# A change to a kernel

A Trainium2 kernel in raw Bass. Each change is traced through the code before it is run; then its result is given, and at the end why.

## The inputs

The reference program's inputs, by name, type and shape:

~~~text
x: float32 [625, 768]
src: int32 [10000]
dst: int32 [10000]
edge_type_4: int32 [10000]
L0_gnn_W1: float32 [4, 768, 768]
L0_gnn_root1: float32 [768, 768]
L0_gnn_b1: float32 [768]
L0_gnn_W2: float32 [4, 768, 768]
L0_gnn_root2: float32 [768, 768]
L0_gnn_b2: float32 [768]
L0_gnn_W3: float32 [4, 768, 768]
L0_gnn_root3: float32 [768, 768]
L0_gnn_b3: float32 [768]
L1_gnn_W1: float32 [768, 768]
L1_gnn_b1: float32 [768]
L1_gnn_W2: float32 [768, 768]
L1_gnn_b2: float32 [768]
L2_gnn_W1: float32 [768, 1024]
L2_gnn_a_src1: float32 [4, 256]
L2_gnn_a_dst1: float32 [4, 256]
L2_gnn_b1: float32 [1024]
L2_gnn_g1: float32 [1024]
L2_gnn_be1: float32 [1024]
L2_gnn_Wr1: float32 [768, 1024]
L2_gnn_br1: float32 [1024]
L2_gnn_W2: float32 [1024, 768]
L2_gnn_a_src2: float32 [1, 768]
L2_gnn_a_dst2: float32 [1, 768]
L2_gnn_b2: float32 [768]
L2_gnn_g2: float32 [768]
L2_gnn_be2: float32 [768]
L2_gnn_Wr2: float32 [1024, 768]
L2_gnn_br2: float32 [768]
L3_gnn_W1: float32 [768, 768]
L3_gnn_a_src1: float32 [8, 96]
L3_gnn_a_dst1: float32 [8, 96]
L3_gnn_b1: float32 [768]
L3_gnn_W2: float32 [768, 768]
L3_gnn_a_src2: float32 [1, 768]
L3_gnn_a_dst2: float32 [1, 768]
L3_gnn_b2: float32 [768]
~~~

## The kernel

This version passes the check below. Parts that the changes do not touch are left out, as marked.

~~~python
from contextlib import ExitStack
import concourse.bass as bass
from concourse import mybir
F32 = mybir.dt.float32
F32R = mybir.dt.float32r
BF16 = mybir.dt.bfloat16
FP16 = mybir.dt.float16
I32 = mybir.dt.int32
I16 = mybir.dt.int16
ALU = mybir.AluOpType
ACT = mybir.ActivationFunctionType
AX = mybir.AxisListType
N = 625
D = 768
E = 10000
BP = 125
NB = N // BP
KC = D // 128
HW = 384
NREL = 4
RLAYERS = 3
ET = E // BP
PAIRS = 2
BUCKETS = PAIRS * NB
BLOCK_TILES = 88
GROUP = BLOCK_TILES // 2
# ... lines 27 to 32 left out
DIGITS = 7
GROUP_WORDS = -(-GROUP // DIGITS)
# ... lines 35 to 68 left out
        self.index = g.index + 1 if g else 0
# ... lines 70 to 142 left out
    for at in halves:
# ... lines 144 to 150 left out
class Memory:
    def __init__(self, nc):
        base = (nc.sbuf_base + 63) // 64 * 64
        def at(name, shape, dt, offset):
            return nc.alloc_sbuf_tensor_at(name, shape, dt, offset=base + offset)
# ... lines 156 to 164 left out
        al = ah + 50112
        ci = al + 50176
        h = ci + 6272
        bias = h + 6208
# ... lines 169 to 179 left out
        self.adj = [at(f"adjacency{r}", [128, NB, NC], F32R, al + (NREL - 1 - r) * 12544)
                    for r in range(NREL)]
# ... lines 182 to 184 left out
        self.bias0 = at("rgcn_bias", [128, RLAYERS, D], F32, bias)
        self.packed = at("packed_sums", [128, NB, NC], F32, ah + 25056)
        self.snapped = at("packed_snapped", [128, 2, NC], F32, ah + 37600)
        self.perm = at("slot_onehot", [128, 2, 128, BATCH], FP16, ah + 25056)
        self.goal = at("tile_onehot", [128, 2, 2, BLOCK_TILES, BATCH], FP16, ah + 29152)
        self.same = at("same_tile", [128, 2, BLOCK_TILES, BATCH], FP16, ah + 34784)
        self.iota_w = at("iota_wide", [128, 128, BATCH], FP16, ah + 37600)
# ... lines 192 to 194 left out
        self.oh_src = at("onehot_src", [128, BLOCK_TILES, BP + 1], BF16, al)
        self.oh_dst = at("onehot_dst", [128, OH_RING, NC], BF16, al + 22176)
        self.iota = at("iota", [128, N + 1], FP16, al + 34720)
        def edge(name, shape, dt, offset):
            return at(name, shape, dt, ci + offset)
        self.edges_i = edge("edges_int", [128, 3, ET], I32, 0)
        self.src_f = edge("src_f", [128, ET], F32, 960)
# ... lines 202 to 208 stand in the diff
        self.later = edge("bucket_after", [128, PAIRS * GROUP_WORDS * DIGITS], F32, 2656)
        self.word_f = edge("word_f", [128, 3 * GROUP_WORDS], F32, 3072)
        self.word_i = edge("tile_words", [128, 3 * GROUP_WORDS + 1], I32, 3168)
        self.tile_no = edge("tile_numbers", [128, PAIRS, GROUP_WORDS * DIGITS], F32, 3264)
        self.lower = edge("lower_buckets", [128, BUCKETS, BUCKETS], F32, 3680)
        self.sizes = edge("lower_sizes", [128, BUCKETS, BUCKETS], F32, 4096)
# ... lines 215 to 221 stand in the diff
        self.tile_f = edge("tile_f", [128, ET], F32, 7200)
        self.col_sums = edge("column_sums", [128, BUCKETS], BF16, 7520)
        self.key_h = edge("key_h", [128, ET], FP16, 8192)
        self.code_h = edge("code_h", [128, ET], FP16, 8352)
        self.slot_h = edge("slot_h", [128, ET], FP16, 8512)
        self.tile_h = edge("tile_h", [128, ET], FP16, 8672)
        self.local_f = edge("local_f", [128, ET], F32, 8832)
        self.s_odd = edge("sorted_odd", [128, BLOCK_TILES], F32, 9760)
        self.s_src = edge("sorted_src", [128, BLOCK_TILES], F32, 10112)
        self.s_val = edge("sorted_value", [128, BLOCK_TILES], F32, 10464)
        self.dst_pair = edge("dst_of_sweep", [128, 3, GROUP], F32, 11520)
        self.before = at("strictly_before", [128, BP], BF16, tail + 3072)
        self.init_rows = at("init_rows", [128, BP], BF16, tail + 3328)
        self.ones_b = at("ones_bf16", [128, 2], BF16, tail + 3584)
        self.degs = at("degrees", [128, NREL, NB], F32, tail)
        self.inv = at("inv_degrees", [128, NREL, NB], F32, tail + 96)
# ... lines 238 to 262 left out
        self.tiles = at("score_tiles", [128, 12, N], F32, ah + 56416)
# ... lines 264 to 275 left out
        self.al = at("al", [128, NB, 2 * HEADS3], F32, ah + 99008)
# ... lines 277 to 300 left out
        self.br1 = [at("br1_first", [128, HW], F32, h + 4096), at("br1_rest", [128, HID - HW], F32, bias + 6272)]
        self.max_scratch = at("max_scratch", [128, N], F32, bias + 6272)
def program(nc, x, src, dst, etype, weights, rgcn_bias, gcn_bias, vec, out):
    ctx = ExitStack()
    with ctx:
        nc.disable_value_cache = True
        mem = Memory(nc)
        ps = ctx.enter_context(nc.psum_tensor("psum", [128, 8 * 512], F32))
        def sem(name):
            return ctx.enter_context(nc.semaphore(name))
        consts_ready = sem("consts_ready")
        counts_cleared = sem("counts_cleared")
        edges_loaded = sem("edges_loaded")
# ... lines 314 to 319 stand in the diff
        ranked = sem("ranked")
        same_ready = sem("same_ready")
# ... lines 322 to 331 left out
        sweep_read = sem("sweep_read")
# ... lines 333 to 362 left out
        vchain = sem("vchain")
# ... lines 364 to 386 left out
        SWEEPS = 3
        READS = NB + 2
# ... lines 389 to 408 left out
        def turn_bank(q, banks):
            return banks[q % len(banks)]
# ... lines 411 to 416 stand in the diff
            for b in range(BATCHES):
                out += [("fill", b), ("perms", b)]
                if 0 <= b - 2 < NB:
                    out.append(("turn", b - 2))
                if 0 <= b - 4 < NB:
                    out.append(("lower", b - 4))
            out += [("weights", 0, RAW), ("sorted",)]
            for s in range(SWEEPS):
                for t in range(GROUP):
                    out.append(("tile", s, t))
                    if (s, t) in WEIGHTS_AFTER:
                        out.append(("weights",) + WEIGHTS_AFTER[s, t])
                    if t in ROOTS_AFTER[s]:
                        out.append(("root",) + roots.pop(0))
                    if s and t >= 14 and t % 5 == 4 and (t - 14) // 5 < NB:
                        out.append(("odd", s - 1, (t - 14) // 5))
                out.append(("sweep", s))
                if s < SWEEPS - 1:
                    out.append(("root",) + roots.pop(0))
# ... lines 436 to 511 left out
        def apart(q, h):
# ... lines 513 to 566 left out
        def _(sp):
            for i, v in enumerate((src, dst, etype)):
                sp.dma_start(mem.edges_i[0:BP, i, :], v.rearrange("(p t) -> p t", t=ET)).then_inc(edges_loaded, 16)
# ... lines 570 to 583 left out
            sp.wait_ge(over_read, 1 + 2 * NREL)
# ... lines 585 to 605 left out
        def _(pool):
            nc.gpsimd.iota(mem.iota[:, :], pattern=[[1, N + 1]], base=0, channel_multiplier=0,
                           allow_small_or_imprecise_dtypes=True)
            nc.gpsimd.memset(mem.ident[:, :], 0.0)
            nc.gpsimd.memset(mem.ones_b[:, :], 1.0)
            nc.gpsimd.memset(mem.before[:, :], 1.0).then_inc(consts_ready, 1)
            pool.wait_ge(consts_ready, 1)
            nc.gpsimd.affine_select(out=mem.ident[:, :], in_=mem.ident[:, :], compare_op=ALU.not_equal, fill=1.0,
# ... lines 614 to 619 stand in the diff
            nc.gpsimd.iota(mem.node[:, 0, :], pattern=[[BP, NB]], base=1, channel_multiplier=1,
                           allow_small_or_imprecise_dtypes=True)
            nc.gpsimd.iota(mem.node[:, 1, :], pattern=[[-BP, NB]], base=N, channel_multiplier=-1,
                           allow_small_or_imprecise_dtypes=True)
            nc.gpsimd.memset(mem.init_rows[0:2, :], -float(MIDDLE))
            nc.gpsimd.memset(mem.init_cols[0:2, :], 1.0).then_inc(consts_ready, 1)
            nc.gpsimd.iota(mem.tile_no[:, :, :], pattern=[[128 * GROUP, PAIRS], [128, GROUP_WORDS * DIGITS]], base=0,
                           channel_multiplier=0, allow_small_or_imprecise_dtypes=True)
            nc.gpsimd.memset(mem.lower[:, :, :], 128.0).then_inc(consts_ready, 1)
            pool.wait_ge(consts_ready, 4)
            nc.gpsimd.affine_select(out=mem.lower[:, :, :], in_=mem.lower[:, :, :], compare_op=ALU.is_gt, fill=0.0,
                                    base=0, pattern=[[1, BUCKETS], [-1, BUCKETS]], channel_multiplier=0
                                    ).then_inc(consts_ready, 1)
            pool.wait_ge(blocks_known, 1)
            nc.gpsimd.memset(mem.init_cols[0:1, :], float(BASE))
# ... lines 635 to 640 stand in the diff
                ins.then_inc(place_steps, 1)
                pool.wait_ge(place_steps, placed[0])
            def place_tiles():
                first, swap = mem.first, mem.swap[0:1, :]
                tiles, later = mem.tile_no[0:1, :, :].rearrange("p a b -> p (a b)"), mem.later[0:1, :]
                place = mem.place[0:1, :, :].rearrange("p a b -> p (a b)")
                words = [mem.word_f[0:1, i * GROUP_WORDS:(i + 1) * GROUP_WORDS] for i in range(3)]
                both = mem.word_f[0:1, 0:PAIRS * GROUP_WORDS]
                pool.wait_ge(sizes_ready, 1)
                nc.gpsimd.tensor_scalar(mem.word_i[0:1, 3 * GROUP_WORDS:], swap, float(GROUP * (BP + 1)), None, ALU.mult)
                place_step(nc.gpsimd.tensor_scalar(place, tiles, first[0:1, 1:2], None, ALU.is_ge))
                for b in range(2, BUCKETS):
                    place_step(nc.gpsimd.tensor_scalar(later, tiles, first[0:1, b:b + 1], float(1 - NB if b == NB else 1),
                                                       ALU.is_ge, ALU.mult))
                    place_step(nc.gpsimd.tensor_tensor(place, place, later, ALU.add))
                place_step(nc.gpsimd.tensor_copy(both, mem.place[0:1, :, DIGITS - 1]))
                for i in reversed(range(DIGITS - 1)):
                    place_step(nc.gpsimd.tensor_scalar(both, both, 8.0, None, ALU.mult))
                    place_step(nc.gpsimd.tensor_tensor(both, both, mem.place[0:1, :, i], ALU.add))
                place_step(nc.gpsimd.tensor_tensor(words[2], words[1], words[0], ALU.subtract))
                place_step(nc.gpsimd.tensor_scalar(words[2], words[2], swap, None, ALU.mult))
                place_step(nc.gpsimd.tensor_tensor(words[2], words[2], words[0], ALU.add))
# ... lines 663 to 778 left out
        def _(act):
# ... lines 780 to 789 left out
            def read_bank(m):
                nc.scalar.activation(mem.packed[0:BP, m, 0:512], bank(m), ACT.Copy).then_inc(sweep_read, 1)
            def read_tails(s):
                act.wait_ge(sweep_done, s + 1)
                act.wait_ge(decoded, s * PER_SWEEP)
                nc.scalar.activation(mem.packed[0:BP, 0:4, 512:NC],
                                     bank(5).rearrange("p (m n) -> p m n", m=4)[:, :, 0:TAIL], ACT.Copy
                                     ).then_inc(sweep_read, 1)
                nc.scalar.activation(mem.packed[0:BP, 4, 512:NC], bank(6, 0, TAIL), ACT.Copy).then_inc(sweep_read, 1)
            def read_odd(s, m):
                t = mem.snapped[0:BP, m % 2, :]
                act.wait_ge(sweep_read, s * READS + (m + 3 if s == SWEEPS - 1 else READS))
                nc.scalar.activation(t, mem.packed[0:BP, m, :], ACT.Copy, bias=SNAP, scale=1.0 / BASE
                                     ).then_inc(snapped, 1)
                act.wait_ge(snapped, s * NB + m + 1)
                if s < 2:
                    o = mem.cnt[0:BP, 2 * s + 1, m, :]
                else:
                    o = mem.odd[0:BP, m, :]
                nc.scalar.activation(o, t, ACT.Copy, bias=-SNAP).then_inc(odd_ready, 1)
# ... lines 810 to 813 left out
            def h_hi(i, m, u, scale=None):
                act.wait_ge(h_done, i + 1)
                p, slot = span(m), i % 2
                if scale is None:
                    nc.scalar.activation(mem.hh[0:p, slot, 0:HW], bank(ring_bank(u), 0, HW, p), ACT.Copy
                                         ).then_inc(h_hi_ready, 1)
                else:
                    nc.scalar.activation(mem.hh[0:p, slot, 0:HW], bank(ring_bank(u), 0, HW, p), ACT.Copy,
                                         scale=scale[0:p, m:m + 1]).then_inc(h_hi_ready, 1)
            def first_split(a, e):
                for c in range(a, e):
                    act.wait_ge(raw_loaded[c % RAW], 16 * (c // RAW + 1))
                    if c >= WRING:
# ... lines 827 to 832 stand in the diff
                if step[0] == "turn":
# ... lines 834 to 839 stand in the diff
                        first_split(*FIRST_SPLITS[step[1:]])
                    if last_sweep is not None:
                        for m in range(2, NB):
                            read_odd(last_sweep, m)
                        last_sweep = None
                elif step[0] == "sweep":
# ... lines 846 to 852 stand in the diff
                        read_odd(step[1], 1)
                        last_sweep = step[1]
            def counts_cast(r, m):
                act.wait_ge(decoded, (SWEEPS - 1) * PER_SWEEP + m + 1)
                p = span(m)
                nc.scalar.activation(mem.adj[r][0:p, m, :], mem.cnt[0:p, r, m, :], ACT.Identity,
                                     bias=mem.offset[0:p, r // 2:r // 2 + 1]).then_inc(adj_ready, 1)
# ... lines 860 to 870 stand in the diff
                if i == H_UNITS + 2:
                    act.wait_ge(gdeg_ready, 1)
                    nc.scalar.activation(mem.deg[0:BP, :], mem.deg[0:BP, :], ACT.Sqrt).then_inc(gsqrt_ready, 1)
            pre_order = list(PRE_SLOTS)
            def load_chunk(c):
# ... lines 876 to 878 left out
                if k == 0:
                    if n >= 2:
                        ends = [x for x, o in enumerate(PRE) if o[2] == LAYERS[o[0]].k - 1]
                        act.wait_ge(pre_used, ends[n - 2] + 1)
                    a, width = q.pieces[p]
                    for side in range(2):
                        act.dma_start(mem.pre_rows[:, n % 2, side, 0:width],
                                      vec[A_ROWS[i][side]][a:a + width].rearrange("(a n) -> a n", a=1)
                                      .to_broadcast([128, width])).then_inc(pre_rows_loaded[n % 2], 16)
# ... lines 888 to 892 left out
            act.wait_ge(over_read, 1 + 2 * NREL)
# ... lines 894 to 918 left out
            def norm(n, source, dest):
                def stage(m):
                    act.wait_ge(shift_ready[n], m + 1)
                    nc.scalar.activation(dest(m), source(m), ACT.Identity, bias=mem.shift[0:BP, m:m + 1],
                                         scale=mem.std[0:BP, m:m + 1]).then_inc(normed[n], 1)
# ... lines 924 to 949 left out
            def keep_row(h):
                act.wait_ge(row_sent, h + 1)
                a = row_col(Q0)
                nc.scalar.activation(kept_row(h), ps[0:BP, a:a + N], ACT.Copy, scale=1.0 - SLOPE).then_inc(row_kept, 1)
# ... lines 954 to 967 left out
            def source_exp(q, h, k):
                t = source_tile(q, h, k)
                act.wait_ge(tile_scored, scored(q, h, k))
                nc.scalar.activation(t, t, ACT.Exp, bias=mem.al_src2[0:BP, k, h:h + 1]).then_inc(tile_exp, 1)
# ... lines 972 to 982 left out
            def feature_product(q, loads={}):
                n = len(q.pieces)
                for g, bank_ in enumerate(q.banks[0:NB * n]):
# ... lines 986 to 1003 left out
                    if g == NB - 1:
                        act.wait_ge(al_turned, q.index + 1)
# ... lines 1006 to 1035 left out
            def out_scaled(q, u, dest):
                act.wait_ge(z_ready, (u if q.index == 0 else len(Q0.units) + u // 2) + 1)
# ... lines 1038 to 1044 left out
                nc.scalar.activation(dest, bank(q.out_bank(u), 0, width), ACT.Copy, scale=z).then_inc(part_read, 1)
# ... lines 1046 to 1128 left out
            def elu_exp(h):
# ... lines 1130 to 1136 left out
                if h < LAST:
                    nc.scalar.activation(strip(h), strip(h), ACT.Relu).then_inc(elu_pos, 1)
# ... lines 1139 to 1143 left out
            def head_read(h):
                act.wait_ge(z_ready, len(Q0.units) + NB + h + 1)
                for m in range(NB):
                    ins = nc.scalar.activation(strip(h)[:, m, :], head_out(h)[:, m, 0:C3], ACT.Copy,
                                               scale=mem.z[0:BP, m, h % 2:h % 2 + 1])
# ... lines 1149 to 1180 left out
        def _(dve):
            steps = [0]
            def link(ins):
                steps[0] += 1
                ins.then_inc(vchain, 1)
                dve.wait_ge(vchain, steps[0])
# ... lines 1187 to 1196 left out
                    ins.then_inc(xT_lo_ready, 1)
            dve.wait_ge(edges_loaded, 48)
            for i, t in enumerate((mem.src_f, mem.dst_f, mem.typ_f)):
# ... lines 1200 to 1224 stand in the diff
            link(nc.vector.tensor_scalar(mem.size_i[:, 0, :], bank(3, 0, BUCKETS, 128), 127.0, None, ALU.add))
            link(nc.vector.tensor_scalar(mem.size_i[:, 1, :], mem.size_i[:, 0, :], 7, None, ALU.logical_shift_right))
            link(nc.vector.tensor_copy(mem.size_f[:, :], mem.size_i[:, 1, :]))
            dve.wait_ge(consts_ready, 5)
            link(nc.vector.tensor_tensor(mem.sizes[:, :, :], mem.lower[:, :, :],
                                         mem.size_f[:, :].unsqueeze(1).to_broadcast([128, BUCKETS, BUCKETS]), ALU.mult))
            link(nc.vector.tensor_reduce(mem.first[:, :], mem.sizes[:, :, :], AX.X, ALU.add))
            nc.vector.tensor_scalar(mem.swap[:, :], mem.first[:, NB:NB + 1], 128.0 * (GROUP + 1), None, ALU.is_ge
                                    ).then_inc(sizes_ready, 1)
            for b in range(BUCKETS):
                ins = nc.vector.scalar_tensor_tensor(mem.ranks[0:BP, b, :], bank(1 + b // NB, b % NB * ET, (b % NB + 1) * ET),
                                                     mem.first[0:BP, b:b + 1], mem.inside[0:BP, b, :], ALU.add, ALU.mult)
            link(ins)
            link(nc.vector.tensor_reduce(mem.tile_f[0:BP, :], mem.ranks[0:BP, :, :].rearrange("p b t -> p t b"),
                                         AX.X, ALU.add))
            link(nc.vector.tensor_copy(mem.rank_i[0:BP, 0, :], mem.tile_f[0:BP, :]))
# ... lines 1241 to 1244 left out
            def over_width(t, b, width):
                return t[0:BP, b * BATCH:(b + 1) * BATCH].unsqueeze(1).to_broadcast([BP, width, BATCH])
            def fill(b):
# ... lines 1248 to 1250 left out
                same = mem.same[0:BP, r, :, :]
                nc.vector.tensor_tensor(same, mem.iota_w[0:BP, 0:BLOCK_TILES, :], over_width(mem.tile_h, b, BLOCK_TILES),
                                        ALU.is_equal).then_inc(same_ready, 1)
# ... lines 1254 to 1259 stand in the diff
                ins.then_inc(perm_ready, 1)
            def sorted_edges():
                dve.wait_ge(sorted_done, 1)
                p, q = bank(0, 0, BLOCK_TILES, 128), bank(0, BLOCK_TILES, 2 * BLOCK_TILES, 128)
                nc.vector.tensor_scalar(mem.s_odd[:, :], q, 256.0, None, ALU.is_ge)
                nc.vector.tensor_scalar(mem.s_src[:, :], q, -128.0, None, ALU.add)
                nc.vector.tensor_copy(mem.dst_pair[:, 0, :], p[:, 0:GROUP])
                nc.vector.tensor_scalar(mem.dst_pair[:, 1, :], p[:, GROUP:], -1024.0, None, ALU.add)
                link(nc.vector.tensor_scalar(mem.first_pair[:, :], p[:, 0:GROUP], -1024.0, None, ALU.add))
# ... lines 1269 to 1274 stand in the diff
                nc.vector.tensor_scalar(mem.offset[:, 0:1], mem.swap[:, :], -float(MIDDLE), float(MIDDLE), ALU.mult, ALU.add)
                nc.vector.tensor_scalar(mem.offset[:, 1:2], mem.swap[:, :], float(MIDDLE), None, ALU.mult)
                link(nc.vector.scalar_tensor_tensor(t, mem.dst_pair[:, 1, :], 1024.0, mem.first_pair[:, :], ALU.add, ALU.subtract))
                link(nc.vector.scalar_tensor_tensor(t, t, mem.swap[:, :], mem.first_pair[:, :], ALU.mult, ALU.add))
            def onehots(s, t):
# ... lines 1280 to 1286 stand in the diff
                                        None, ALU.is_equal).then_inc(onehot_ready, 1)
            def decode(s, m):
                dve.wait_ge(odd_ready, s * NB + m + 1)
                v = mem.packed[0:BP, m, :]
                if s < PAIRS:
                    nc.vector.scalar_tensor_tensor(mem.cnt[0:BP, 2 * s, m, :], mem.cnt[0:BP, 2 * s + 1, m, :], -float(BASE), v,
                                                   ALU.mult, ALU.add).then_inc(decoded, 1)
                else:
                    e, o = mem.even[0:BP, m % 2, :], mem.odd[0:BP, m, :]
                    link(nc.vector.scalar_tensor_tensor(e, o, -float(BASE), v, ALU.mult, ALU.add))
                    for t, at in ((e, added[0]), (o, added[0] + 1)):
                        c = mem.cnt[0:BP, bass.ds(at, 1), m, :].rearrange("p a n -> p (a n)")
                        ins = nc.vector.scalar_tensor_tensor(c, t, 2.0 * MIDDLE, c, ALU.add, ALU.add)
                    ins.then_inc(decoded, 1)
# ... lines 1301 to 1309 left out
            for step in plan:
                if step[0] == "fill":
                    fill(step[1])
                elif step[0] == "sorted":
# ... lines 1314 to 1316 left out
                elif step[0] == "weights":
                    weights_lo(*step[1:])
# ... lines 1319 to 1324 stand in the diff
                elif step[0] == "odd":
                    decode(*step[1:])
            def h_lo(i, m, u, scale=None):
# ... lines 1328 to 1330 left out
                if scale is None:
                    nc.vector.tensor_tensor(o, p, h, ALU.subtract).then_inc(h_lo_ready, 1)
                else:
                    nc.vector.scalar_tensor_tensor(o, p, scale[0:q, m:m + 1], h, ALU.mult, ALU.subtract
                                                   ).then_inc(h_lo_ready, 1)
            dve.wait_ge(decoded, PAIRS * PER_SWEEP)
            link(nc.vector.tensor_reduce(mem.row_sum[0:BP, :], mem.cnt[0:BP, :, :, N].rearrange("p r m -> p m r"),
                                         AX.X, ALU.add))
            for j in range(2):
                ins = nc.vector.scalar_tensor_tensor(mem.flag[0:BP, j, :], mem.row_sum[0:BP, :], float(EXACT - NREL * MIDDLE),
                                                     mem.node[0:BP, j, :], ALU.is_ge, ALU.mult)
            link(ins)
            nc.vector.tensor_reduce(mem.cand[0:BP, :], mem.flag[0:BP, :, :], AX.X, ALU.max).then_inc(cand_ready, 1)
            dve.wait_ge(sweep_done, SWEEPS)
# ... lines 1345 to 1528 left out
                ins.then_inc(wa_ready, 1)
            def beside(l, f, i):
                for c in PRE_SLOTS.get((l, f, i), []):
# ... lines 1532 to 1542 stand in the diff
                    if 4 <= i < 4 + (NREL - 1) * NB:
                        counts_lo(1 + (i - 4) // NB, (i - 4) % NB)
                    if i >= NB:
# ... lines 1546 to 1549 left out
                if l == 0 and f == 1:
# ... lines 1551 to 1554 left out
                    if i == 7:
                        dve.wait_ge(over_done, 2 * NREL + 1)
# ... lines 1557 to 1564 left out
                if l == 1 and f == 1 and i < 2 * NB:
                    if i == 0:
                        dve.wait_ge(res_loaded, 16)
                        dve.wait_ge(over_read, 2 * NREL + 1)
# ... lines 1569 to 1628 left out
            def masks(n):
                m, half = n // 2, n % 2
# ... lines 1631 to 1678 left out
            def scores_begin(q):
# ... lines 1680 to 1684 left out
                dve.wait_ge(al_ready, q.index + 1)
# ... lines 1686 to 1688 left out
                nc.vector.tensor_tensor(lo_, mem.al[0:BP, :, 0:q.heads], hi_.bitcast(F32), ALU.subtract).then_inc(al_split, 1)
# ... lines 1690 to 1830 left out
            def q1_stat(b, half):
                dve.wait_ge(part_read, Q1.unit0 + 2 * b + half + 1)
# ... lines 1833 to 1907 left out
            def last_half(b, half):
                dve.wait_ge(part_done, Q3.unit0 + 2 * b + half + 1)
# ... lines 1910 to 1934 left out
        def _(pe):
# ... lines 1936 to 1981 left out
            def agg1(layer, f, s, after_gemm):
# ... lines 1983 to 1986 left out
                if layer == 0 and s == NB - 1:
                    pe.wait_ge(over_read, 2 * NREL + 3)
# ... lines 1989 to 2007 left out
            def permute(b):
                pe.wait_ge(perm_ready, b + 1)
                for c in range(BATCH):
                    ins = nc.tensor.matmul(bank(0, 0, 2 * BLOCK_TILES, 128), mem.perm[0:BP, b % 2, :, c],
# ... lines 2012 to 2019 left out
            def begin_sweep(s):
                pe.wait_ge(onehot_ready, s * GROUP + 1)
# ... lines 2022 to 2024 left out
                for i, b in enumerate((5, 6, 0, 1, 2, 3, 4)):
                    if s:
                        pe.wait_ge(sweep_read, (s - 1) * READS + i + 1)
                    w = TAIL if b == 6 else 512
                    nc.tensor.matmul(bank(b, 0, w), mem.init_rows[0:2, :], mem.init_cols[0:2, 0:w], start=True, stop=False,
                                     skip_group_check=True)
# ... lines 2031 to 2040 stand in the diff
                n = s * GROUP + t
                place, word, k = pe.alloc_register(f"place{n}"), words[s * GROUP_WORDS + t // DIGITS], t % DIGITS
# ... lines 2043 to 2048 stand in the diff
                    sources = mem.oh_src[:, :, :].rearrange("p t n -> p (t n)")[:, bass.ds(half[0] + t * (BP + 1), BP)]
                for w, o in ((0, ps[0:BP, bass.ds(v * 4, 512)]), (512, ps[0:BP, bass.ds(v + NB * 512, TAIL)])):
                    ins = nc.tensor.matmul(o, sources, mem.oh_dst[:, n % OH_RING, w:w + 512 if w == 0 else NC],
                                           start=False, stop=(t == GROUP - 1), skip_group_check=True)
                ins.then_inc(sweep_done if t == GROUP - 1 else onehot_used, 1)
            count_blocks()
            for step in plan:
                if step[0] == "perms":
                    permute(step[1])
                    if step[1] == BATCHES - 2:
                        load_words()
                elif step[0] == "turn":
                    if step[1] == 0:
                        pe.wait_ge(x_loaded, 16)
                    turn(KC, of(mem.xn), 0, step[1])
                elif step[0] == "root":
# ... lines 2065 to 2071 stand in the diff
                for j in range(2):
                    ins = nc.tensor.matmul(bank(7, 128 + j * BP, 128 + (j + 1) * BP),
                                           mem.cand[0:BP, j:j + 1].to_broadcast([BP, BP]), mem.ident[0:BP, 0:BP],
# ... lines 2075 to 2084 left out
            def dinv_rows():
                pe.wait_ge(dinv_ready, 1)
                pe.wait_ge(over_read, 2 * NREL)
# ... lines 2088 to 2097 left out
            def wait_bank(l, u):
# ... lines 2099 to 2105 left out
                elif v < 0:
                    pe.wait_ge(root_read, (l - 1) * 2 * NB + v + 1)
                elif v % HALF < H_UNITS:
# ... lines 2109 to 2111 left out
            def product(l, f, i):
                u = f * (HALF if l else H_UNITS) + i
                wait_bank(l, u)
                k0 = (f * (L0_CHUNKS // 2) if l else (2 + f * NREL) * KC) + i // NB * KC
# ... lines 2116 to 2122 left out
            def agg(l, f, i):
                r, s = i // NB, i % NB
                n = f * H_UNITS + i
                if l == 0 and f == 0:
# ... lines 2127 to 2132 stand in the diff
                          l * OUT_L + f * H_UNITS + (r - 1) * NB if n or l else None, HX if l + f == 0 else HW)
            def relations(l, f, first=0):
                for i in range(first, H_UNITS):
# ... lines 2136 to 2138 left out
                    if l == 0 and i % NB == 0 and i + f:
                        r = (f * H_UNITS + i) // NB - 1
                        if r < NREL:
# ... lines 2142 to 2144 left out
                    elif l == 0 and f == 1:
# ... lines 2146 to 2207 left out
            def mask_row(n):
                m, half = n // 2, n % 2
# ... lines 2210 to 2231 left out
            def first_piece(q, xh, xl, u0, m):
                pe.wait_ge(xT_lo_ready, u0 + (NB + m + 1 if q.index == 3 else 2 * (m + 1)))
# ... lines 2234 to 2240 left out
                if m == 0:
                    pe.wait_ge(wa_ready, q.index + 1)
# ... lines 2243 to 2274 left out
            def turn_scores(q):
                pe.wait_ge(al_split, q.index + 1)
# ... lines 2277 to 2284 left out
            def send_row(q, h):
                if h == 0:
                    pe.wait_ge(al_copied, q.index + 1)
# ... lines 2288 to 2347 left out
            def sum_tile(q, j, between=None):
# ... lines 2349 to 2352 left out
                if j == 0:
                    pe.wait_ge(gemm_read, q.gemm0 + NB * len(q.pieces))
                    if q.loops:
                        pe.wait_ge(feat_biased, NB * (q.index + 1))
# ... lines 2357 to 2570 left out
~~~

## The check

Each version is built for the chip and then run in the instruction-level simulator with its race detector on. The run must end, and the outputs must be finite and agree with the reference within bounds. A version can fail by a data race, a semaphore race, a deadlock, NaN or inf, wrong values, a read of memory that it has not written, or a refusal by the build. The simulator fills memory that was never written with NaN and refuses most reads of bytes that still belong to an earlier tile. The race detector takes semaphore waits and drains, with what follows from them, as order. Queue order serves between TensorE's matmuls and transposes, except in the row-tile case below; on another engine it does not order a compute instruction's write after an earlier compute instruction's read, whatever the distance. It also counts as data races, when nothing orders them, two engines on one PSUM bank and 32-partition quadrant, reads included; two matmuls from different row tiles of one tiling mode into one bank and quadrant; and two Pool instructions in which different Q7 cores both read or both write the same 16 partitions, the cores being counted from each operand's start partition. A wait on an engine's compute instruction covers its earlier compute instructions. Most reads of SBUF or PSUM bytes last written under another tensor's name are refused, padding included.

## Change 1, to the kernel above

~~~diff
--- before.py
+++ after.py
@@ -202,7 +202,11 @@
         self.dst_f = edge("dst_f", [128, ET], F32, 1280)
         self.typ_f = edge("typ_f", [128, ET], F32, 1600)
         self.code_f = edge("code_f", [128, ET], F32, 1920)
-        self.beyond = at("beyond_bucket", [128, BUCKETS - 1, ET], F32, al + 40000)
+        self.beyond = at("beyond_bucket", [128, BUCKETS - 1, ET], BF16, al + 40000)
+        self.bounds = at("bucket_bounds", [128, BUCKETS - 1, ET], FP16, al + 41440)
+        self.neg_src = at("negative_src", [128, BLOCK_TILES], F32, al + 44480)
+        self.neg_val = at("negative_value", [128, BLOCK_TILES], F32, al + 44832)
+        self.apart = at("src_apart", [128, 4, BP], FP16, al + 45184)
         self.inside = at("inside_bucket", [128, BUCKETS, ET], BF16, al + 42880)
         self.ranks = at("ranks", [128, BUCKETS, ET], F32, al + 44480)
         self.place = edge("tile_block", [128, PAIRS * GROUP_WORDS, DIGITS], F32, 2240)
@@ -215,7 +219,8 @@
         self.first = edge("bucket_first_slot", [128, BUCKETS], F32, 4512)
         self.size_i = edge("bucket_tiles_int", [128, 2, BUCKETS], I32, 4576)
         self.size_f = edge("bucket_tiles", [128, BUCKETS], F32, 4672)
-        self.order_f = edge("order_key", [128, ET], F32, 4736)
+        self.order_h = edge("order_key", [128, ET], FP16, 4736)
+        self.over_block = edge("over_block", [128, NB - 1, ET], F32, 5248)
         self.first_pair = edge("dst_of_second_pair", [128, GROUP], F32, 5056)
         self.rank_i = edge("rank_int", [128, 3, ET], I32, 5920)
         self.high_f = edge("high_f", [128, ET], F32, 6880)
@@ -314,6 +319,12 @@
         x_loaded = sem("x_loaded")
         bias_loaded = sem("bias_loaded")
         edges_ready = sem("edges_ready")
+        bounds_ready = sem("bounds_ready")
+        key_steps = sem("key_steps")
+        keys_ready = sem("keys_ready")
+        negatives_ready = sem("negatives_ready")
+        apart_ready = sem("apart_ready")
+        source_ready = sem("source_ready")
         blocks_known = sem("blocks_known")
         columns_counted = sem("columns_counted")
         columns_ready = sem("columns_ready")
@@ -411,6 +422,8 @@
         def ring_bank(u):
             return 5 + u % 2
         ROOTS_AFTER = ((8, 17, 26, 35), (14, 24, 34), (22,))
+        ACT_SOURCES = {4 * i: [(0, 4 * i + 11), (1, 4 * i + 3), (1, 4 * i + 5)] for i in range(9)}
+        MADE_BY_ACT = [n for i in sorted(ACT_SOURCES) for n in ACT_SOURCES[i]]
         WEIGHTS_AFTER = {(0, 4): (RAW, RAW + 1), (1, 10): (WRING, 15)}
         def adjacency_plan():
             out, roots = [], [(f, m) for f in range(2) for m in range(NB)]
@@ -614,6 +627,8 @@
                                     base=0, pattern=[[-1, 128]], channel_multiplier=1)
             nc.gpsimd.affine_select(out=mem.before[:, :], in_=mem.before[:, :], compare_op=ALU.is_gt, fill=0.0,
                                     base=0, pattern=[[1, BP]], channel_multiplier=-1).then_inc(consts_ready, 1)
+            nc.gpsimd.iota(mem.bounds[:, :, :], pattern=[[BP, BUCKETS - 1], [0, ET]], base=BP, channel_multiplier=0,
+                           allow_small_or_imprecise_dtypes=True).then_inc(bounds_ready, 1)
             nc.gpsimd.iota(mem.iota_w[:, :, :], pattern=[[1, 128], [0, BATCH]], base=0, channel_multiplier=0,
                            allow_small_or_imprecise_dtypes=True).then_inc(iota_ready, 1)
             nc.gpsimd.memset(mem.ones[:, :], 1.0)
@@ -635,6 +650,27 @@
             nc.gpsimd.memset(mem.pick[:, :, :].bitcast(F32), 0.0)
             nc.gpsimd.memset(mem.dinv[:, :], 0.0)
             nc.gpsimd.memset(mem.oh_dst[:, :, N:NC], 1.0).then_inc(consts_ready, 1)
+            keyed = [0]
+            def key_step(ins):
+                keyed[0] += 1
+                ins.then_inc(key_steps, 1)
+                pool.wait_ge(key_steps, keyed[0])
+            def edge_keys():
+                pool.wait_ge(edges_ready, 1)
+                for b in range(1, NB):
+                    ins = nc.gpsimd.tensor_scalar(mem.over_block[0:BP, b - 1, :], mem.src_f[0:BP, :], float(BP * b), -float(BP),
+                                                  ALU.is_ge, ALU.mult)
+                nc.gpsimd.tensor_scalar(mem.local_f[0:BP, :], mem.high_f[0:BP, :], -512.0, 128.0, ALU.mult, ALU.add)
+                key_step(nc.gpsimd.tensor_scalar(mem.code_f[0:BP, :], mem.typ_f[0:BP, :], 256.0, None, ALU.mult))
+                key_step(nc.gpsimd.tensor_tensor(mem.local_f[0:BP, :], mem.local_f[0:BP, :], mem.code_f[0:BP, :], ALU.add))
+                key_step(nc.gpsimd.tensor_tensor(mem.local_f[0:BP, :], mem.local_f[0:BP, :], mem.src_f[0:BP, :], ALU.add))
+                for b in range(1, NB):
+                    out = mem.local_f if b < NB - 1 else mem.code_h
+                    key_step(nc.gpsimd.tensor_tensor(out[0:BP, :], mem.local_f[0:BP, :], mem.over_block[0:BP, b - 1, :], ALU.add))
+                key_step(nc.gpsimd.tensor_scalar(mem.code_f[0:BP, :], mem.high_f[0:BP, :], 1024.0, None, ALU.mult))
+                nc.gpsimd.tensor_tensor(mem.key_h[0:BP, :], mem.code_f[0:BP, :], mem.dst_f[0:BP, :], ALU.add
+                                        ).then_inc(keys_ready, 1)
+            edge_keys()
             placed = [0]
             def place_step(ins):
                 placed[0] += 1
@@ -827,6 +863,20 @@
                         act.wait_ge(w_used, c - WRING + 1)
                     nc.scalar.activation(mem.wh[:, c % WRING, :], mem.raw[:, c % RAW, :], ACT.Copy
                                          ).then_inc(w_hi_ready, 1)
+            def sources(tiles):
+                act.wait_ge(negatives_ready, 1)
+                at = MADE_BY_ACT.index(tiles[0])
+                for i, (s, t) in enumerate(tiles):
+                    n = s * GROUP + t
+                    if at + i >= 4:
+                        act.wait_ge(source_ready, at + i - 3)
+                    nc.scalar.activation(mem.apart[:, (at + i) % 4, :], mem.iota[:, 0:BP], ACT.Abs, bias=mem.neg_src[:, n:n + 1]
+                                         ).then_inc(apart_ready, 1)
+                for i, (s, t) in enumerate(tiles):
+                    n = s * GROUP + t
+                    act.wait_ge(apart_ready, at + i + 1)
+                    nc.scalar.activation(mem.oh_src[:, n, 0:BP], mem.apart[:, (at + i) % 4, :], ACT.Relu,
+                                         bias=mem.s_val[:, n:n + 1], scale=mem.neg_val[:, n:n + 1]).then_inc(source_ready, 1)
             FIRST_SPLITS = {(0, 4): (10, 15), (1, 0): (15, 16), (1, 4): (16, 2 * WRING)}
             last_sweep = None
             for step in plan:
@@ -834,6 +884,8 @@
                     turn_hi(0, KC, mem.xh, ACT.Copy, step[1])
                     if step[1] in (2, 4):
                         first_split((step[1] - 2) // 2 * RAW, step[1] // 2 * RAW)
+                elif step[0] == "tile" and step[1] == 0 and step[2] in ACT_SOURCES:
+                    sources(ACT_SOURCES[step[2]])
                 elif step[0] == "root":
                     root_out(*step[1:])
                     if step[1:] in FIRST_SPLITS:
@@ -846,7 +898,7 @@
                     read_tails(step[1])
                     for m in range(NB):
                         read_bank(m)
-                        if step[1] == SWEEPS - 1:
+                        if step[1] == SWEEPS - 1 and m == 0:
                             read_odd(step[1], m)
                     if step[1] < SWEEPS - 1:
                         read_odd(step[1], 0)
@@ -860,11 +912,12 @@
             counts_cast(0, 0)
             for i in range(H_LAYER):
                 h_hi(i, i % NB, i)
-                if i < 3:
-                    for m in ((1,), (2, 3), (4,))[i]:
-                        counts_cast(0, m)
-                elif i < 3 + (NREL - 1) * NB:
-                    counts_cast(1 + (i - 3) // NB, (i - 3) % NB)
+                if i < 4:
+                    for m in ((1,), (2, 3), (4,), ())[i]:
+                        read_odd(SWEEPS - 1, m)
+                    counts_cast(0, i + 1)
+                elif i < 4 + (NREL - 1) * NB:
+                    counts_cast(1 + (i - 4) // NB, (i - 4) % NB)
                 if i == NB - 1:
                     nc.scalar.activation(mem.ctot[0:BP, :, :], mem.cnt[0:BP, 0, :, 0:N], ACT.Identity,
                                          bias=mem.offset[0:BP, 0:1]).then_inc(ctot_begun, 1)
@@ -1200,25 +1253,17 @@
                 ins = nc.vector.tensor_copy(t[0:BP, :], mem.edges_i[0:BP, i, :])
             link(ins)
             link(nc.vector.tensor_scalar(mem.high_f[0:BP, :], mem.typ_f[0:BP, :], 2.0, 1.0, ALU.is_ge, ALU.mult))
-            link(nc.vector.scalar_tensor_tensor(mem.order_f[0:BP, :], mem.high_f[0:BP, :], float(N), mem.src_f[0:BP, :],
-                                                ALU.mult, ALU.add))
-            for b in range(1, BUCKETS):
-                ins = nc.vector.tensor_scalar(mem.beyond[0:BP, b - 1, :], mem.order_f[0:BP, :], float(BP * b), None, ALU.is_ge)
-            link(ins)
+            nc.vector.scalar_tensor_tensor(mem.order_h[0:BP, :], mem.high_f[0:BP, :], float(N), mem.src_f[0:BP, :],
+                                           ALU.mult, ALU.add).then_inc(edges_ready, 1)
+            dve.wait_ge(edges_ready, 1)
+            dve.wait_ge(bounds_ready, 1)
+            link(nc.vector.tensor_tensor(mem.beyond[0:BP, :, :],
+                                         mem.order_h[0:BP, :].unsqueeze(1).to_broadcast([BP, BUCKETS - 1, ET]),
+                                         mem.bounds[0:BP, :, :], ALU.is_ge))
             nc.vector.tensor_scalar(mem.inside[0:BP, 0, :], mem.beyond[0:BP, 0, :], -1.0, 1.0, ALU.mult, ALU.add)
             nc.vector.tensor_copy(mem.inside[0:BP, BUCKETS - 1, :], mem.beyond[0:BP, BUCKETS - 2, :])
             nc.vector.tensor_tensor(mem.inside[0:BP, 1:BUCKETS - 1, :], mem.beyond[0:BP, 0:BUCKETS - 2, :],
                                     mem.beyond[0:BP, 1:BUCKETS - 1, :], ALU.subtract).then_inc(blocks_known, 1)
-            link(nc.vector.tensor_reduce(mem.tile_f[0:BP, :], mem.beyond[0:BP, :, :].rearrange("p b t -> p t b"),
-                                         AX.X, ALU.add))
-            nc.vector.scalar_tensor_tensor(mem.key_h[0:BP, :], mem.high_f[0:BP, :], 1024.0, mem.dst_f[0:BP, :],
-                                           ALU.mult, ALU.add)
-            nc.vector.tensor_scalar(mem.local_f[0:BP, :], mem.tile_f[0:BP, :], -float(BP), 128.0, ALU.mult, ALU.add)
-            link(nc.vector.scalar_tensor_tensor(mem.code_f[0:BP, :], mem.high_f[0:BP, :], -2.0, mem.typ_f[0:BP, :],
-                                                ALU.mult, ALU.add))
-            nc.vector.tensor_tensor(mem.local_f[0:BP, :], mem.local_f[0:BP, :], mem.order_f[0:BP, :], ALU.add)
-            link(nc.vector.tensor_scalar(mem.code_f[0:BP, :], mem.code_f[0:BP, :], 256.0, None, ALU.mult))
-            nc.vector.tensor_tensor(mem.code_h[0:BP, :], mem.code_f[0:BP, :], mem.local_f[0:BP, :], ALU.add)
             dve.wait_ge(columns_counted, 1)
             nc.vector.tensor_copy(mem.col_sums[0:ET, :], ps[0:ET, 0:BUCKETS]).then_inc(columns_ready, 1)
             dve.wait_ge(ranked, 1)
@@ -1254,6 +1299,8 @@
                 nc.vector.tensor_tensor(mem.perm[0:BP, r, :, :], mem.iota_w[0:BP, :, :], over_width(mem.slot_h, b, 128),
                                         ALU.is_equal)
                 dve.wait_ge(same_ready, b + 1)
+                if b == 0:
+                    dve.wait_ge(keys_ready, 1)
                 for k, data in enumerate((mem.key_h, mem.code_h)):
                     ins = nc.vector.tensor_tensor(mem.goal[0:BP, r, k, :, :], same, over_width(data, b, BLOCK_TILES),
                                                   ALU.mult)
@@ -1269,6 +1316,9 @@
                 nc.vector.tensor_scalar(mem.s_val[:, :], mem.s_odd[:, :], float(BASE - 1), 1.0, ALU.mult, ALU.add)
                 link(nc.vector.scalar_tensor_tensor(mem.s_src[:, :], mem.s_odd[:, :], -256.0, mem.s_src[:, :],
                                                     ALU.mult, ALU.add))
+            def negatives():
+                nc.vector.tensor_scalar(mem.neg_src[:, :], mem.s_src[:, :], -1.0, None, ALU.mult)
+                nc.vector.tensor_scalar(mem.neg_val[:, :], mem.s_val[:, :], -1.0, None, ALU.mult).then_inc(negatives_ready, 1)
             def last_sweep_keys():
                 t = mem.dst_pair[:, 2, :]
                 nc.vector.tensor_scalar(mem.added_i[0:1, :], mem.swap[0:1, :], -2.0, 2.0, ALU.mult, ALU.add)
@@ -1280,7 +1330,7 @@
                 n = s * GROUP + t
                 if n >= OH_RING:
                     dve.wait_ge(onehot_used, n - OH_RING + 1)
-                if s < PAIRS:
+                if s < PAIRS and (s, t) not in MADE_BY_ACT:
                     nc.vector.tensor_scalar(mem.oh_src[:, n, 0:BP], mem.iota[:, 0:BP], mem.s_src[:, n:n + 1],
                                             mem.s_val[:, n:n + 1], ALU.is_equal, ALU.mult)
                 nc.vector.tensor_scalar(mem.oh_dst[:, n % OH_RING, 0:N], mem.iota[:, 0:N], mem.dst_pair[:, s, t:t + 1],
@@ -1319,6 +1369,8 @@
                 elif step[0] == "lower":
                     turn_lo(0, KC, mem.xh, mem.xl, False, step[1])
                 elif step[0] == "tile":
+                    if step[1:] == (0, 2):
+                        negatives()
                     if step[1:] == (1, 0):
                         last_sweep_keys()
                     onehots(*step[1:])
@@ -1532,11 +1584,10 @@
                     score_weights(c)
                 r, s = i // NB, i % NB
                 if l == 0 and f == 0:
-                    if i == 0:
+                    if i < 4:
+                        decode(SWEEPS - 1, i + 1)
+                    if i == 1:
                         rows_over()
-                    if i < 3:
-                        for m in ((1, 2), (3,), (4,))[i]:
-                            decode(SWEEPS - 1, m)
                     if i == 3:
                         for m in range(NB):
                             counts_lo(0, m)
@@ -2031,10 +2082,12 @@
             words, half = [], []
             def load_words():
                 pe.wait_ge(place_ready, 1)
-                words[:] = nc.values_load_multi_w_load_instructions(
-                    mem.word_i[0:1, 0:3 * GROUP_WORDS], engines=[mybir.EngineType.PE], min_val=0,
-                    max_val=512 * (8 ** DIGITS - 1) // 7)[1]
-                half.append(pe.value_load(mem.word_i[0:1, 3 * GROUP_WORDS:], min_val=0, max_val=GROUP * (BP + 1)))
+                a = len(words)
+                words.extend(nc.values_load_multi_w_load_instructions(
+                    mem.word_i[0:1, a:a + GROUP_WORDS], engines=[mybir.EngineType.PE], min_val=0,
+                    max_val=512 * (8 ** DIGITS - 1) // 7)[1])
+                if len(words) == 3 * GROUP_WORDS:
+                    half.append(pe.value_load(mem.word_i[0:1, 3 * GROUP_WORDS:], min_val=0, max_val=GROUP * (BP + 1)))
             def tile_sums(s, t):
                 if t == 0:
                     begin_sweep(s)
@@ -2043,6 +2096,8 @@
                 pe.reg_alu(place, word >> 3 * k if k else word, 896, ALU.bitwise_and)
                 v = pe.snap(place, donate=True, min_val=0, max_val=128 * (NB - 1))
                 pe.wait_ge(onehot_ready, n + 1)
+                if (s, t) in MADE_BY_ACT:
+                    pe.wait_ge(source_ready, MADE_BY_ACT.index((s, t)) + 1)
                 if s < PAIRS:
                     sources = mem.oh_src[:, n, 0:BP]
                 else:
@@ -2065,7 +2120,9 @@
                     early(*step[1:])
                 elif step[0] == "tile":
                     tile_sums(*step[1:])
-            pe.wait_ge(sweep_read, SWEEPS * READS)
+                    if step[1] < SWEEPS - 1 and step[2] == 20:
+                        load_words()
+            pe.wait_ge(sweep_read, (SWEEPS - 1) * READS + 2)
             def broadcast_rows():
                 pe.wait_ge(cand_ready, 1)
                 pe.wait_ge(early_read, 2 * NB)
@@ -2127,6 +2184,8 @@
                     pe.wait_ge(adj_ready, i + 1)
                     if s == NB - 1:
                         pe.wait_ge(over_read, 2 * (r + 1))
+                if l == 0 and f == 0 and i == 0:
+                    pe.wait_ge(sweep_read, SWEEPS * READS)
                 if l and f == 0 and i == 0:
                     pe.wait_ge(xT_lo_ready, (l + 1) * UNITS)
                 aggregate(mem.adj[r], s, n % 2, l * H_LAYER + n, s == NB - 2,
~~~

### Trace

1. The diff, in order.
- `beyond` becomes BF16. New on `al`: `bounds`, `neg_src`, `neg_val`, `apart`.
- `order_f` becomes FP16 `order_h`. New on `ci`: `over_block`, [128, NB-1, ET] F32 at 5248.
- Six semaphores, `ACT_SOURCES` and `MADE_BY_ACT` are added.
- Pool gets an iota into `bounds`, and `edge_keys()` takes over `local_f`, `code_f`, `code_h`, `key_h`.
- ACT gets `sources(tiles)`. Its last-sweep `read_odd` and `counts_cast` calls are re-spread.
- DVE compares with `bounds` in one instruction, loses the key code, waits on `keys_ready` in `fill(0)`, and gets `negatives()`. `onehots` skips ACT's tiles, and `decode` is re-spread.
- PE loads words in three parts, waits on `source_ready`, and splits the `sweep_read` wait.

2. Layout on `al`. `beyond` is 9*80*2 = 1440 bytes, 40000 to 41440. `bounds` is 1440, to 42880, where `inside` starts. `inside` takes 1600, to 44480. `ranks` is 3200, 44480 to 47680. `neg_src` covers 44480 to 44832, `neg_val` to 45184, and `apart` (4*125*2 = 1000) to 46184, all inside `ranks`. Do the new names meet a live `ranks`? Its last printed read is the `tensor_reduce` into `tile_f`, under `link`. DVE writes the negatives after that, and ACT writes `apart` only after `negatives_ready`. Those three are ordered.

3. The same bytes later hold `adj[0]`, at al + 37632. Does `counts_cast(0, m)` overwrite `neg_src` or `apart` while ACT still reads them? The last Relu raises `source_ready` to 27, PE waits for it before tile (1, 37), `sweep_done` follows, and ACT waits on that in `read_tails`. That chain closes it.

4. Layout on `ci`. `order_h` is 160 bytes, 4736 to 4896. `first_pair` is 44*4 = 176, 5056 to 5232. `over_block` has NB-1 = 4 rows of 80*4 = 320 bytes, 1280 in all, so 5248 to 6528. Row 2 is 5888 to 6208 and row 3 is 6208 to 6528. But `rank_i` stands at 5920 with 3*80*4 = 960 bytes, to 6880. Row 0 of `rank_i` is 5920 to 6240, so it shares bytes with rows 2 and 3 of `over_block`, on partitions 0 to 124 in both cases. Does anything keep the two lifetimes apart?

5. Pool side. After `blocks_known` come the memsets, ending in `mem.oh_dst[:, :, N:NC]` with the sixth `consts_ready`. Then `edge_keys` writes the four rows and reads them one by one in `mem.local_f ..., mem.over_block[0:BP, b - 1, :]`. By key step number: 1 is `code_f`; 2 and 3 are the two adds; 4, 5, 6 and 7 read rows 0, 1, 2 and 3; 8 is the high part. The last instruction raises `keys_ready`. `key_steps` is waited on by Pool alone.

6. DVE side. After `inside` it waits for `columns_counted`, writes `col_sums`, waits for `ranked`, works out the sizes, waits for `consts_ready` 5, does the ranks, reduces to `tile_f`, and runs `link(nc.vector.tensor_copy(mem.rank_i[0:BP, 0, :], mem.tile_f[0:BP, :]))`. Every line from the `ranked` wait to this write is printed. The `consts_ready` 5 increment is the `lower` affine_select, which precedes `edge_keys`. The `keys_ready` wait stands in `fill(0)`, after the write.

7. Could `ranked` or `columns_counted` carry the order through PE, whose `count_blocks` is partly left out? The new semaphores are waited on only in added lines, and no PE addition names `keys_ready` or `key_steps`. Older Pool signals after `edge_keys` come from placement, which first waits for `sizes_ready`, and DVE raises that after `ranked`; PE cannot need them before `ranked`. The sixth `consts_ready` is attached to the memset before `edge_keys`, so it does not cover what follows. DVE's write of `rank_i` row 0 and Pool's writes and reads of `over_block` rows 2 and 3 therefore have no order in either direction. The Trainium skill's architecture page says the engines run in parallel and synchronise only through semaphores, and that unsynchronised access to the same memory is a hazard.

8. What would each interleaving give? If Pool finishes first, the bytes happen to be right; if DVE comes first, a Pool read meets bytes written under `rank_i`, or Pool destroys the rank. Either way the pair is unordered, which the detector reports on its own account.

9. `bounds`: the iota gives 125 to 1125 and `order_h` reaches 625 + 624 = 1249; both are exact in FP16. DVE waits for `bounds_ready` and `edges_ready` first. The 0/1 values of `beyond` are exact in BF16. The key algebra: 128 - 512*high + 256*type + src - 125*block matches the old code including its high offset of 625 less five blocks, which cancel. That hunk holds.

10. ACT tiles. `ACT_SOURCES[0]` is (0, 11), (1, 3), (1, 5), and `ACT_SOURCES[32]` ends with (0, 43), (1, 35), (1, 37); the 27 are distinct. Does `sources` at tile (0, 0) deadlock on `negatives()` at DVE tile (0, 2)? DVE needs no ACT product for its tiles 0 to 2 beyond the earlier plan steps, so it is reached. The slot reuse wait `at + i - 3` at index 4 is 1, the Relu of index 0, emitted in the previous group. The value is relu(v - v*|d|): v at distance 0, else 0, as v is at least 1. All of it holds.

11. PE words. Calls after permute `BATCHES - 2`, at (0, 20) and at (1, 20) load 7, 14, then 21 words, the last also `half`. Sweep 1 starts at word 7 and sweep 2 at word 14, each loaded before use. The late `sweep_read` wait comes before the first aggregate, and `READS` = 7 gives 16 then 21.

12. Forecast: everything else traced closes, but `over_block` runs 608 bytes into `rank_i`, and Pool and DVE use the shared bytes with no wait between them. The absence of order is independent of timing, so a data race is expected first.

Verdict before the run: it fails with a data race (chance of passing: 4 in 100).

### Result

The version failed with a data race.

~~~text
RaceCondition: Single-core race (core 0)
WRITE(rank_int_104) without proper synchronization with prior op READ(over_block_102) which is Pool instruction #36, but this WRITE is only synchronized with Pool instructions through #21.
Prior Instruction I-478 :  PL TensorTensor wait:S[key_steps]>=5 out=[dt.float32@local_f_112_set:[[80, 125], [1, 80]]] in=[dt.float32@local_f_112_set:[[80, 125], [1, 80]], dt.float32@over_block_102_set+160:[[320, 125], [1, 80]]] op=AluOpType.add  update:S[key_steps]++1
Current Instruction I-3126 : DVE TensorCopy wait:S[vchain]>=10 out=[dt.int32@rank_int_104_set:[[240, 125], [1, 80]]] in=[dt.float32@tile_f_106_set:[[80, 125], [1, 80]]]  update:S[vchain]++1
~~~

## Trying a fix

Steps 4 and 7 found this: DVE's WRITE to `rank_int` is ordered only through Pool instruction #21, and Pool's READ of `over_block` row 2 (+160) is #36. DVE must wait for `keys_ready` before that write; a wait needs no free space in the partly shown layout.

~~~diff
--- before.py
+++ after.py
@@ -1283,4 +1283,5 @@
             link(nc.vector.tensor_reduce(mem.tile_f[0:BP, :], mem.ranks[0:BP, :, :].rearrange("p b t -> p t b"),
                                          AX.X, ALU.add))
+            dve.wait_ge(keys_ready, 1)
             link(nc.vector.tensor_copy(mem.rank_i[0:BP, 0, :], mem.tile_f[0:BP, :]))
             nc.vector.tensor_scalar(mem.rank_i[0:BP, 1, :], mem.rank_i[0:BP, 0, :], 127, None, ALU.bitwise_and)
~~~

`keys_ready` is raised by the last instruction of `edge_keys`, after all reads of `over_block`, so both shared rows are covered and later `rank_i` rows follow. No cycle arises: `edge_keys` needs only `edges_ready` and its own steps, and the Pool code before it needs `blocks_known`, both raised earlier by DVE. The later wait in `fill` stays true. The remaining risk is a second fault hidden behind this one, in the ACT tiles or the re-spread decoding. Chance of passing: 82 in 100.

The patched version passed the check.

The run confirms that the `keys_ready` wait ends the reported race and showed no second fault, though not on a chip. It cures the fault, since every Pool access to `over_block` comes before the increment that the wait needs. It gives up the overlap of the end of `edge_keys` with DVE's work from the `rank_i` write to `fill(0)`. `key_steps` at 7 would already cover the last read; moving `over_block` off `rank_i` is the other place to mend.

## Why change 1 failed

The deciding rule is in the Trainium skill's architecture page: engines run in parallel, and unsynchronised access to the same memory is a hazard. Before the change there was no `over_block`, and DVE computed the keys in its own sequence. A chip is exposed too: DVE's write between Pool's write and read of the shared bytes corrupts the edge codes, and a later Pool write destroys ranks. Not run on a chip.

The trace in hindsight. The forecast was right. Step 4 decided it with the byte ranges, and steps 5 to 7 showed that no wait joins the two lifetimes. Step 7 leaned on the partly omitted `count_blocks`; the message settles that doubt, since it puts the Pool instructions that DVE's write is ordered after well short of the read. The pass of the patched version agrees with the closures in steps 2, 3, 9, 10 and 11, as far as a simulator run can show.

To carry over. When a change places a new tensor at a hand-written offset and moves work on it to another engine, add up its end in bytes against every neighbour, then look for an order between the two users that holds before the later one first touches the shared bytes. A wait that comes after that access, like the one in `fill(0)`, does not order it.
